# Group-normalised eight-head self-attention block with normalised output projection and residual

A Trainium2 kernel in raw Bass, and a series of changes to it. Each change is traced through the code, then its result is given.

For each of four batches the kernel group-normalises and channel-normalises the input, projects queries, keys and values for eight heads, runs softmax attention, normalises the result, projects it and adds the residual. A prologue fills the first head's buffers; then each head runs 32 units, each handling two 512-column score blocks, with the next head's projections placed beside them. The tensor engine writes eight PSUM banks: 0 to 2 for scores, 3 for projections and turns, 4 and 5 for the row-maximum pass and output projection, 6 for probabilities times values, 7 for small products. The scalar engine takes exponentials and high halves, the vector engine takes remainders, maxima and norms, gpsimd sums the probabilities, and the sync engine issues the DMAs. All order between engines comes from explicit semaphore counts that accumulate over units, heads and batches.

## The inputs

The reference program's inputs, by name, type and shape:

~~~text
x: float32 [4, 512, 64, 32]
L0_conv_w_qkv: float32 [512, 1536]
L0_conv_b_qkv: float32 [1536]
L0_conv_w_out: float32 [512, 512]
L0_conv_b_out: float32 [512]
L0_conv_gamma1: float32 [512]
L0_conv_beta1: float32 [512]
L0_conv_gamma2: float32 [512]
L0_conv_beta2: float32 [512]
~~~

## The kernel

This version passes the check below. Parts that the changes do not touch are left out, as marked.

~~~python
import concourse.bass as bass
from concourse import mybir
from contextlib import ExitStack
F32 = mybir.dt.float32
F32R = mybir.dt.float32r
ALU = mybir.AluOpType
ACT = mybir.ActivationFunctionType
AX = mybir.AxisListType
P = 128
BATCH, C, T = 4, 512, 2048
HEADS = 8
DH = C // HEADS
SCALE = float(DH) ** -0.5
EPS = 1e-5
GROUP = C // 32
NK = C // P
W = 512
NT = T // W
KB = T // P
UPB = KB // 2
UNITS = NT * UPB
LAG = 2
BANK_S = [0, 1, 2]
BANK_PROJ = 3
BANK_MX = [4, 5]
BANK_PV = 6
BANK_MISC = 7
AHEAD = UPB // 2
QK_PROJ = {4 * t + i: (t, i, 3) for t in range(NT) for i in range(3)}
V_PROJ = {16 + 2 * t + i: (t, i, 2) for t in range(NT) for i in range(2)}
V_TURN = [{16 + 2 * t: t for t in range(NT)},
          {24 + 2 * t: t for t in range(NT)}]
LOAD_WEIGHTS, SPLIT_QK, SPLIT_V = 16, 21, 23
NM_TURN = {UPB * n + AHEAD: n + 1 for n in range(NT)}
FOLD = {UPB * n + LAG: n - 1 for n in range(NT)}
LOAD_WO, LOAD_OB, SPLIT_WO, LOAD_Z = 1, 5, 10, 14
OUT_STATS = {UPB * t + LAG + 10: t for t in range(NT - 1)}
OUT_NORM = 21
OUT_EARLY = 2
OUT_TURN = {OUT_NORM + 1 + n: divmod(n, NK) for n in range(OUT_EARLY * NK)}
BANK_TURN = BANK_PROJ
BANK_OUT = BANK_MX
OPEN = 4
def max_steps(slot, u):
    n, s = divmod(2 * (u + AHEAD), 4 * NT)
    return [(*divmod(n + 1, NT), s + i) for i in range(2)] if n + 1 < NT or slot.has_next else []
def ended(plan, u):
    t, part, parts = plan.get(u - 1, (0, 0, 2))
    return t if part == parts - 1 else None
PRO_MX = 24
SLOT_MX = 4 * KB
BATCH_MX = SLOT_MX * HEADS
class Slot:
    def __init__(self, b, p, odd, last_pair=False, first=False):
        self.odd, self.first = odd, first
        self.has_next, self.has_pair = not (last_pair and odd), not last_pair
        self.h = b * HEADS + p * 2 + odd
# ... lines 58 to 64 left out
def opening(b):
    return [(Slot(b, 0, 0, first=True), u) for u in range(OPEN)]
def turn(b, p, last_pair=False):
    even, odd = Slot(b, p, 0, last_pair, first=True), Slot(b, p, 1, last_pair)
    units = [(even, u) for u in range(OPEN, UNITS)] + [(odd, u) for u in range(UNITS)]
    return units + ([] if last_pair else [(Slot(b, p + 1, 0), u) for u in range(OPEN)])
def program(nc, x, w_qkv, b_qkv, w_out, b_out, gamma1, beta1, gamma2, beta2, out):
# ... lines 72 to 75 left out
    z_dram = nc.dram_tensor("z_scratch", (BATCH, P, NK, T), F32, kind="Internal").ap()
    o_dram = nc.dram_tensor("o_scratch", (BATCH, T, C), F32, kind="Internal").ap()
    o_v = o_dram.rearrange("b (t p) c -> b p t c", p=P)
    ctx = ExitStack()
    with ctx:
        def sb(name, shape, dt=F32):
            return ctx.enter_context(nc.sbuf_tensor(name, shape, dt))
        def sem(name):
            return ctx.enter_context(nc.semaphore(name))
        with ExitStack() as shared:
            gb = shared.enter_context(nc.sbuf_tensor("gb", [P, NK, T], F32))
            xb = shared.enter_context(nc.sbuf_tensor("xb", [P, NK, T], F32))
        with ExitStack() as shared:
            ob = shared.enter_context(nc.sbuf_tensor("ob", [P, KB, C], F32))
# ... lines 90 to 100 left out
        with ExitStack() as shared:
            sq1 = shared.enter_context(nc.sbuf_tensor("sq1", [P, NK, W], F32))
# ... lines 103 to 143 left out
        ps = ctx.enter_context(nc.psum_tensor("ps", [P, 8, W], F32))
# ... lines 145 to 175 left out
        def _(sp):
# ... lines 177 to 179 left out
            def load_qk_weights(b_h, h):
                sp.wait_ge(qk_lo, h * NT)
                sp.wait_ge(wq_lo, h)
                for i in range(2):
# ... lines 184 to 187 left out
            def load_v_weights(b_p, pair):
                sp.wait_ge(vt_ready, pair * NT)
                sp.wait_ge(wv_lo, pair)
                col = b_p * P + 2 * C
                sp.dma_start(wv_raw[:, :, :], w_v[:, :, bass.ds(col, P)]).then_inc(wv_in, 16)
                sp.dma_start(b_v[:, :], b_qkv[bass.ds(col, P)].rearrange("(p o) -> p o", o=1)).then_inc(wv_in, 16)
# ... lines 194 to 198 left out
            def max_row(h, s, q):
                sp.wait_ge(nm_t_ready, h * NT + q + 1)
                sp.dma_start(q_lm[s][DH:DH + 1, q * W:(q + 1) * W].bitcast(F32).rearrange("o (a b) -> o a b", a=4),
                             nm_t[:, q % 2, :].bitcast(F32)).then_inc(row_in[q], 16)
            def store_heads(b, b_h, h, q):
                sp.wait_ge(o_ready, h * NT + q + 1)
                sp.dma_start(o_v[bass.ds(b, 1), :, q * 4:(q + 1) * 4, bass.ds(b_h * DH, DH)].rearrange("o p t c -> (o p) t c"),
                             o_st[:, q % 2, :, :]).then_inc(o_out[q % 2], 16)
            def beside_last(b, slot, u):
                if u == LOAD_WO:
                    sp.wait_ge(turn_full, slot.h * NT + NT)
                    sp.dma_start(wo_raw, wo_v).then_inc(wo_in, 16)
                if u == LOAD_OB:
                    sp.wait_ge(pv_done, slot.units)
                    for i in range(2):
                        sp.wait_ge(o_out[i], slot.stores)
                    for t in range(NT):
                        sp.dma_start(ob[:, t * 4:(t + 1) * 4, 0:C - DH],
                                     o_v[bass.ds(b, 1), :, t * 4:(t + 1) * 4, 0:C - DH].rearrange("o p t c -> (o p) t c")
                                     ).then_inc(ob_in[t], 16)
                if u == LOAD_Z:
                    sp.wait_ge(wo_lo, b + 1)
                    sp.wait_ge(z_out, b * (16 * NT) + 16 * NT)
                    for c in range(NK):
                        load_z(b, 0, c)
            def load_z(b, t, c):
                sp.dma_start(z_st[:, c, :],
                             z_dram[bass.ds(b, 1), :, c, t * W:(t + 1) * W].rearrange("o p t -> (o p) t")).then_inc(z_in[c], 16)
            def load_x(b, ahead):
                for k in range(NK):
                    sp.dma_start(xb[:, k, :], x_v[bass.ds(b + ahead, 1), :, k, :].rearrange("o p t -> (o p) t")).then_inc(x_in[k], 16)
            load_x(0, 0)
            def beside(b, p, slot, u):
                s, b_h = slot.odd, p * 2 + slot.odd
                if not slot.has_next:
                    beside_last(b, slot, u)
                if u in FOLD and not (slot.first and u == LAG) and (slot.has_next or FOLD[u] < 0):
                    q = FOLD[u]
                    store_heads(b, b_h + (-1 if q < 0 else 0), slot.h + (-1 if q < 0 else 0), q % NT)
                if u == LOAD_WEIGHTS and slot.has_pair:
                    load_qk_weights(b_h + 2, slot.h + 2)
                    if not slot.odd:
                        load_v_weights(p + 1, slot.pair + 1)
                t = ended(QK_PROJ, u)
                if t is not None and slot.has_next:
                    duplicate(slot.h + 1, 1 - s, t)
                if u in NM_TURN:
                    ahead, q = divmod(NM_TURN[u], NT)
                    if not ahead or slot.has_next:
                        max_row(slot.h + ahead, s ^ ahead, q)
            def batch(b, final=False):
                load_qk_weights(0, b * HEADS)
                load_v_weights(0, b * (HEADS // 2))
                for t in range(NT):
                    w = slice(t * W, (t + 1) * W)
                    sp.wait_ge(z_ready, b * NT + t + 1)
                    sp.dma_start(z_dram[bass.ds(b, 1), :, :, w].rearrange("o p k t -> (o p) k t"), xb[:, :, w]).then_inc(z_out, 16)
                for t in range(NT):
                    duplicate(b * HEADS, 0, t)
                load_qk_weights(1, b * HEADS + 1)
                h, units = b * HEADS, opening(b)
                sp.wait_ge(rows_set, b * 4 + 2)
                max_row(h, 0, 0)
                for slot, u in units:
                    beside(b, 0, slot, u)
                with sp.Fori(0, HEADS // 2 - 1) as p:
                    for i, (slot, u) in enumerate(turn(b, p)):
                        beside(b, p if i < 2 * UNITS - OPEN else p + 1, slot, u)
                for slot, u in turn(b, HEADS // 2 - 1, last_pair=True):
                    beside(b, HEADS // 2 - 1, slot, u)
                if not final:
                    sp.wait_ge(pv_done, b * (HEADS * UNITS) + HEADS * UNITS)
                    load_x(b, 1)
                def store_y(t, c):
                    n = t * NK + c
                    sp.wait_ge(y_ready, b * (NT * NK) + n + 1)
                    sp.dma_start(out_v[bass.ds(b, 1), :, c, t * W:(t + 1) * W].rearrange("o p t -> (o p) t"),
                                 z_st[:, c, :]).then_inc(y_out[c], 16)
                for t in range(NT):
                    for c in range(NK):
                        store_y(t, c)
                        if t + 1 < NT:
                            sp.wait_ge(y_out[c], b * (16 * NT) + 16 * (t + 1))
                            load_z(b, t + 1, c)
            with sp.Fori(0, BATCH - 1) as b:
                batch(b)
            batch(BATCH - 1, final=True)
            for c in range(NK):
                sp.wait_ge(y_out[c], BATCH * 16 * NT)
        @block.gpsimd
        def _(pool):
            for tile, value in ((ident, 0.0), (zero, 0.0), (ones, 1.0), (avg_c, 1.0 / C), (avg_g, 1.0 / GROUP)):
                nc.gpsimd.memset(tile[:, :], value).then_inc(const_set, 1)
            pool.wait_ge(const_set, 5)
            nc.gpsimd.affine_select(out=ident[:, :], in_=ident[:, :], compare_op=ALU.not_equal, fill=1.0, base=0,
                                    pattern=[[-1, P]], channel_multiplier=1).then_inc(const_ready, 1)
            groups = avg_g[:, :].rearrange("p (g i) -> p g i", i=GROUP)
            nc.gpsimd.affine_select(out=groups, in_=groups, compare_op=ALU.is_ge, fill=0.0, base=0,
                                    pattern=[[-GROUP, P // GROUP], [0, GROUP]], channel_multiplier=1).then_inc(const_set, 1)
            pool.wait_ge(const_set, 6)
            nc.gpsimd.affine_select(out=groups, in_=groups, compare_op=ALU.is_ge, fill=0.0, base=GROUP - 1,
                                    pattern=[[GROUP, P // GROUP], [0, GROUP]], channel_multiplier=-1).then_inc(const_ready, 1)
            def unit(slot, u):
                q, j = divmod(u, UPB)
                pool.wait_ge(e_ready, slot.units * 2 + (2 * u + 2))
                two = [probs[:, u % 2, i * W:(i + 1) * W] for i in range(2)]
                if j == 0:
                    if q > 1 or not slot.first:
                        pool.wait_ge(fold_full, slot.h * NT + (q - 1))
                    nc.gpsimd.tensor_tensor(acc[:, q % 2, :], two[0], two[1], ALU.add).then_inc(acc_ready, 1)
                else:
                    pool.wait_ge(acc_ready, slot.units + u)
                    nc.gpsimd.tensor_tensor(acc[:, q % 2, :], acc[:, q % 2, :], two[0], ALU.add).then_inc(acc_step, 1)
                    pool.wait_ge(acc_step, slot.h * (UNITS - NT) + (u - q))
                    nc.gpsimd.tensor_tensor(acc[:, q % 2, :], acc[:, q % 2, :], two[1], ALU.add).then_inc(acc_ready, 1)
            def batch(b, final=False):
                for t in range(NT):
                    w = slice(t * W, (t + 1) * W)
                    pool.wait_ge(xn_ready, b * NT + t + 1)
                    nc.gpsimd.tensor_tensor(xb[:, :, w], xb[:, :, w], gb[:, :, w], ALU.add).then_inc(z_ready, 1)
                for s in range(2):
                    if s == 0:
                        pool.wait_ge(z_ready, (b + 1) * NT)
                        pool.wait_ge(xl_ready, (b + 1) * NT)
                    else:
                        pool.wait_ge(z_out, (b + 1) * (16 * NT))
                    zeros, one = (c[DH:P, 0:1].to_broadcast([P - DH, T]) for c in (zero, ones))
                    nc.gpsimd.tensor_tensor(k_h1[s][DH:P, :], one, zeros, ALU.add).then_inc(rows_set, 1)
                    nc.gpsimd.tensor_tensor(q_lm[s][DH:P, :], zeros, zeros, ALU.add).then_inc(rows_set, 1)
                for slot, u in opening(b):
                    unit(slot, u)
                with pool.Fori(0, HEADS // 2 - 1) as p:
                    for slot, u in turn(b, p):
                        unit(slot, u)
                for slot, u in turn(b, HEADS // 2 - 1, last_pair=True):
                    unit(slot, u)
            with pool.Fori(0, BATCH - 1) as b:
                batch(b)
            batch(BATCH - 1, final=True)
        @block.scalar
        def _(act):
            def split_qk(h):
                act.wait_ge(wq_in, h * 64 + 64)
                act.wait_ge(qk_full, h * NT)
                nc.scalar.activation(wq_h[:, :, :], wq_raw[:, :, :], ACT.Copy).then_inc(wq_hi, 1)
            def split_v(pair):
                act.wait_ge(wv_in, pair * 32 + 32)
                act.wait_ge(v_full, pair * NT)
                nc.scalar.activation(wv_h[:, :, :], wv_raw[:, :, :], ACT.Copy).then_inc(wv_hi, 1)
            def qk_halves(h, s, t, free, bank=BANK_PROJ):
                act.wait_ge(pv_done, free)
                act.wait_ge(qk_full, h * NT + (t + 1))
                w = slice(t * W, (t + 1) * W)
                nc.scalar.activation(q_hh[s][0:DH, w], ps[0:DH, bank, :], ACT.Identity, bias=b_qk[0:DH, :])
                nc.scalar.activation(k_hl[s][0:DH, w], ps[DH:P, bank, :], ACT.Identity,
                                     bias=b_qk[DH:P, :]).then_inc(qk_hi, 1)
            def v_rows(pair, t, bank=BANK_PROJ):
                act.wait_ge(v_full, pair * NT + (t + 1))
                nc.scalar.activation(vt[:, t * W:(t + 1) * W], ps[:, bank, :], ACT.Identity,
                                     bias=b_v[:, :]).then_inc(vt_ready, 1)
            def v_halves(h, s, t, free, bank=BANK_PROJ):
                act.wait_ge(turn_full, h * NT + (t + 1))
                act.wait_ge(pv_done, free)
                src = ps[:, bank, :].rearrange("p (t c) -> p t c", c=P)[:, :, s * DH:(s + 1) * DH]
                nc.scalar.activation(v_hl[:, s, t * 4:(t + 1) * 4, 0:DH], src, ACT.Copy).then_inc(v_hi, 1)
            def max_columns(h, q):
                act.wait_ge(nm_full, h * NT + (q + 1))
                act.wait_ge(row_in[(q + 2) % NT], h * 16 if q < 2 else h * 16 + 16)
                nc.scalar.activation(nm_t[:, q % 2, :], ps[0:4, BANK_MISC, 0:P], ACT.Copy).then_inc(nm_t_ready, 1)
            def take_output(slot, q):
                act.wait_ge(pv_done, slot.units + (q + 1) * UPB)
                act.wait_ge(fold_full, slot.h * NT + q)
                nc.scalar.activation(ot[:, :], ps[:, BANK_PV, :], ACT.Copy).then_inc(ot_ready, 1)
            def unit(slot, u):
                s = slot.odd
                if u in FOLD and not (slot.first and u == LAG):
                    take_output(slot, FOLD[u])
                t = ended(QK_PROJ, u)
                if t is not None and slot.has_next:
                    qk_halves(slot.h + 1, 1 - s, t, slot.units)
                t = ended(V_PROJ, u)
                if t is not None and slot.has_pair and slot.odd:
                    v_rows(slot.pair + 1, t)
                if u - 1 in V_TURN[slot.odd] and slot.has_next:
                    v_halves(slot.h + 1, 1 - s, V_TURN[slot.odd][u - 1], slot.units)
                if u - 1 in NM_TURN:
                    ahead, q = divmod(NM_TURN[u - 1], NT)
                    if not ahead or slot.has_next:
                        max_columns(slot.h + ahead, q)
                if u == SPLIT_QK and slot.has_pair:
                    split_qk(slot.h + 2)
                if u == SPLIT_V and slot.has_pair and not slot.odd:
                    split_v(slot.pair + 1)
                act.wait_ge(pl_ready, slot.two_before(u))
                act.wait_ge(acc_ready, slot.two_before(u))
                for i in range(2):
                    act.wait_ge(s_ready, slot.units * 2 + (2 * u + i + 1))
                    e = nc.scalar.activation(probs[:, u % 2, i * W:(i + 1) * W], ps[:, BANK_S[(2 * u + i + 64 * s) % 3], :],
                                             ACT.Exp, scale=SCALE).then_inc(e_ready, 1)
                act.wait_ge(e_ready, slot.units * 2 + (2 * u + 2))
                act.wait_ge(pv_done, slot.two_before(u))
                nc.scalar.activation(ph[:, u % 2, :], probs[:, u % 2, :], ACT.Copy).then_inc(ph_ready, 1)
            def group_std(b, ahead):
                act.wait_ge(gn_dve, b * 4 + (4 * ahead + 3))
                nc.scalar.activation(gs[:, :], gv[:, :], ACT.Sqrt).then_inc(gn_std, 1)
            def output_std(b, t):
                act.wait_ge(ve2_ready, b * NT + t + 1)
                nc.scalar.activation(rs2[:, t * 4:(t + 1) * 4], rs2[:, t * 4:(t + 1) * 4], ACT.Sqrt).then_inc(std2_ready, 1)
            def output_hi(b, t, k):
                n = t * NK + k
                act.wait_ge(tr_ready, b * (NT * NK) + n + 1)
                if n > 1:
                    act.wait_ge(onl_ready, b * (NT * NK) + n - 1)
                nc.scalar.activation(on_st[n % 2], ps[:, BANK_TURN, :], ACT.Identity, scale=par[:, 2, k:k + 1],
                                     bias=par[:, 3, k:k + 1]).then_inc(aff_ready, 1)
                act.wait_ge(aff_ready, b * (NT * NK) + n + 1)
                nc.scalar.activation(xh[:, k, t * W:(t + 1) * W], on_st[n % 2], ACT.Copy).then_inc(onh_ready, 1)
            def beside_last(b, u):
                if u == SPLIT_WO:
                    act.wait_ge(wo_in, b * 16 + 16)
                    nc.scalar.activation(wo_h, wo_raw, ACT.Copy).then_inc(wo_hi, 1)
                if u == OUT_NORM:
                    for t in range(OUT_EARLY):
                        output_std(b, t)
                if u - 1 in OUT_TURN:
                    output_hi(b, *OUT_TURN[u - 1])
            act.wait_ge(par_in, 80)
            group_std(0, 0)
            def batch(b, final=False):
                for i in range(NT + 2):
                    t = i
                    if t < NT:
                        act.wait_ge(dev_ready, b * NT + t + 1)
                        if t > 1:
                            act.wait_ge(var_ready, b * NT + (t - 1))
# ... lines 434 to 454 left out
                for t in range(NT):
                    act.wait_ge(z_ready, b * NT + t + 1)
                    act.wait_ge(xl_ready, b * NT + t + 1)
                    qk_halves(b * HEADS, 0, t, b * (HEADS * UNITS), bank=t)
                for t in range(NT):
                    v_rows(b * (HEADS // 2), t, bank=4 + t)
                for t in range(NT):
                    v_halves(b * HEADS, 0, t, b * (HEADS * UNITS), bank=t)
                act.wait_ge(rows_set, (b + 1) * 4)
                split_qk(b * HEADS + 1)
                max_columns(b * HEADS, 0)
                for slot, u in opening(b):
                    unit(slot, u)
                with act.Fori(0, HEADS // 2 - 1) as p:
                    for slot, u in turn(b, p):
                        unit(slot, u)
                for slot, u in turn(b, HEADS // 2 - 1, last_pair=True):
                    if not slot.has_next:
                        beside_last(b, u)
                    unit(slot, u)
                take_output(Slot(b + 1, 0, 0), -1)
                output_std(b, 2)
                for n in range(2 * NK, NT * NK):
                    if n == 2 * NK + 2:
                        output_std(b, 3)
                    output_hi(b, *divmod(n, NK))
                if not final:
                    group_std(b, 1)
            with act.Fori(0, BATCH - 1) as b:
                batch(b)
            batch(BATCH - 1, final=True)
        @block.vector
        def _(dve):
            def split_qk(h):
                dve.wait_ge(wq_hi, h + 1)
                nc.vector.tensor_tensor(wq_l[:, :, :], wq_raw[:, :, :], wq_h[:, :, :], ALU.subtract).then_inc(wq_lo, 1)
            def split_v(pair):
                dve.wait_ge(wv_hi, pair + 1)
                nc.vector.tensor_tensor(wv_l[:, :, :], wv_raw[:, :, :], wv_h[:, :, :], ALU.subtract).then_inc(wv_lo, 1)
            def qk_remainders(h, s, t, bank=BANK_PROJ):
                dve.wait_ge(qk_hi, h * NT + t + 1)
                w = slice(t * W, (t + 1) * W)
                nc.vector.scalar_tensor_tensor(out=q_lm[s][0:DH, w], in0=ps[0:DH, bank, :], scalar=b_qk[0:DH, :],
                                               in1=q_hh[s][0:DH, w], op0=ALU.add, op1=ALU.subtract)
                nc.vector.scalar_tensor_tensor(out=k_hl[s][DH:P, w], in0=ps[DH:P, bank, :], scalar=b_qk[DH:P, :],
                                               in1=k_hl[s][0:DH, w], op0=ALU.add, op1=ALU.subtract).then_inc(qk_lo, 1)
            def v_remainders(h, s, t, bank=BANK_PROJ):
                dve.wait_ge(v_hi, h * NT + t + 1)
                src = ps[:, bank, :].rearrange("p (t c) -> p t c", c=P)[:, :, s * DH:(s + 1) * DH]
                nc.vector.tensor_tensor(v_hl[:, s, t * 4:(t + 1) * 4, DH:P], src, v_hl[:, s, t * 4:(t + 1) * 4, 0:DH],
                                        ALU.subtract).then_inc(v_lo, 1)
            def reduce_max(h, q, step, base, half, n):
                dve.wait_ge(mx_full, base + (n + 1))
                i, kc = divmod(step, NT)
                nc.vector.tensor_reduce(nm4[:, q % 2, i, kc:kc + 1], ps[:, BANK_MX[n % 2], :], op=ALU.max, axis=AX.X,
                                        negate=True).then_inc(mx_free[n % 2], 1)
                if step == 4 * NT - 1:
                    for parity in range(2):
                        dve.wait_ge(mx_free[parity], half + (n + 2 - parity) // 2)
                    nc.vector.tensor_reduce(nm[:, q % 2, :], nm4[:, q % 2, :, :], op=ALU.min, axis=AX.X).then_inc(nm_ready, 1)
            def take_fold(h, q, stores, direct=False):
                dve.wait_ge(fold_full, h * NT + (q + 1))
                src = ps[:, BANK_MISC, 0:4 * (DH + 1)].rearrange("p (t c) -> p t c", c=DH + 1)
# ... lines 518 to 522 left out
                nc.vector.tensor_tensor(dest, src[:, :, 0:DH],
                                        rden[:, :].rearrange("p (t o) -> p t o", o=1).to_broadcast([P, 4, DH]),
                                        ALU.mult).then_inc(o_ready, 1)
            def output_stats(b, t):
                dve.wait_ge(ob_in[t], b * 16 + 16)
                dve.wait_ge(o_ready, b * (HEADS * NT) + ((HEADS - 1) * NT + t + 1))
                for i in range(4 * t, 4 * t + 4):
                    nc.vector.bn_stats(bn2[:, i, :], ob[:, i, :]).then_inc(bn2_done, 1)
                dve.wait_ge(bn2_done, b * KB + 4 * t + 4)
                nc.vector.memset(carrier[:, :], 0.0)
                for i in range(4 * t, 4 * t + 4):
                    nc.vector.bn_aggr(mv2[:, i, :], bn2[:, i, :]).then_inc(mv2_done, 1)
                dve.wait_ge(mv2_done, b * KB + 4 * t + 4)
                nc.vector.tensor_scalar(rs2[:, 4 * t:4 * t + 4], mv2[:, 4 * t:4 * t + 4, 1], EPS, None,
                                        ALU.add).then_inc(ve2_ready, 1)
            def output_norm(b, t):
                r = rs2[:, 4 * t:4 * t + 4]
                dve.wait_ge(std2_ready, b * NT + t + 1)
                nc.vector.reciprocal(r, r).then_inc(inv2_ready, 1)
                dve.wait_ge(inv2_ready, b * NT + t + 1)
                for i in range(4 * t, 4 * t + 4):
                    on = nc.vector.tensor_scalar(ob[:, i, :], ob[:, i, :], mv2[:, i, 0:1], rs2[:, i:i + 1],
                                                 ALU.subtract, ALU.mult)
                on.then_inc(on_ready, 1)
            def output_lo(b, t, k):
                n = t * NK + k
                dve.wait_ge(onh_ready, b * (NT * NK) + n + 1)
                nc.vector.tensor_tensor(xl[:, k, t * W:(t + 1) * W], on_st[n % 2], xh[:, k, t * W:(t + 1) * W],
                                        ALU.subtract).then_inc(onl_ready, 1)
            def residual(b, t, c):
                n = t * NK + c
                dve.wait_ge(po_ready, b * (NT * NK) + n + 1)
                dve.wait_ge(z_in[c], b * (16 * NT) + 16 * (t + 1))
                nc.vector.scalar_tensor_tensor(out=z_st[:, c, :], in0=ps[:, BANK_OUT[n % 2], :], scalar=par[:, 4, c:c + 1],
                                               in1=z_st[:, c, :], op0=ALU.add, op1=ALU.add).then_inc(y_ready, 1)
            def beside_last(b, u):
                if u == SPLIT_WO:
                    dve.wait_ge(wo_hi, b + 1)
                    nc.vector.tensor_tensor(wo_l, wo_raw, wo_h, ALU.subtract).then_inc(wo_lo, 1)
                if u in OUT_STATS:
                    output_stats(b, OUT_STATS[u])
                if u == OUT_NORM:
                    for t in range(OUT_EARLY):
                        output_norm(b, t)
                if u - 1 in OUT_TURN:
                    output_lo(b, *OUT_TURN[u - 1])
            def channel_stats(b, ahead, k):
                dve.wait_ge(x_in[k], b * 16 + (ahead * 16 + 16))
                for t in range(NT):
                    nc.vector.bn_stats(bn[:, k, t, :], xb[:, k, t * W:(t + 1) * W]).then_inc(bn_done, 1)
# ... lines 573 to 586 left out
            def group_variance(b, ahead):
                dve.wait_ge(gn_sum, b * 2 + (ahead * 2 + 2))
                nc.vector.tensor_scalar(gv[:, :], ps[:, BANK_MISC, 0:NK], EPS, None, ALU.add).then_inc(gn_dve, 1)
            def group_scale(b, ahead):
                dve.wait_ge(gn_std, b + (ahead + 1))
                nc.vector.reciprocal(gs[:, :], gs[:, :]).then_inc(gn_dve, 1)
            def group_norm(b, ahead, k):
                dve.wait_ge(gn_dve, b * 4 + (ahead * 4 + 4))
                nc.vector.tensor_scalar(gb[:, k, :], xb[:, k, :], gm[:, k:k + 1], gs[:, k:k + 1], ALU.subtract,
                                        ALU.mult).then_inc(g_ready, 1)
            def unit(slot, u, b=None):
                s = slot.odd
                if u - 1 in FOLD and not (slot.first and u - 1 == LAG):
                    q = FOLD[u - 1]
                    if q < 0:
                        take_fold(slot.h - 1, NT - 1, slot.stores - 16 * NT // 2)
                    else:
                        take_fold(slot.h, q, slot.stores, direct=not slot.has_next)
                t = ended(QK_PROJ, u)
                if t is not None and slot.has_next:
                    qk_remainders(slot.h + 1, 1 - s, t)
                if u - 1 in V_TURN[slot.odd] and slot.has_next:
                    v_remainders(slot.h + 1, 1 - s, V_TURN[slot.odd][u - 1])
                if u == SPLIT_QK and slot.has_pair:
                    split_qk(slot.h + 2)
                if u == SPLIT_V and slot.has_pair and not slot.odd:
                    split_v(slot.pair + 1)
                for i, (ahead, q, step) in enumerate(max_steps(slot, u)):
                    reduce_max(slot.h + ahead, q, step, slot.mx, slot.mx_half, 2 * u + i)
                if not slot.has_next:
                    beside_last(b, u)
                dve.wait_ge(ph_ready, slot.units + (u + 1))
                dve.wait_ge(pv_done, slot.two_before(u))
                nc.vector.tensor_tensor(pl[:, u % 2, :], probs[:, u % 2, :], ph[:, u % 2, :],
                                        ALU.subtract).then_inc(pl_ready, 1)
# ... lines 622 to 624 left out
            for k in range(NK):
                channel_stats(0, 0, k)
            for step in (channel_moments, group_moments, group_variance, group_scale):
                step(0, 0)
            for k in range(NK):
                group_norm(0, 0, k)
            def batch(b, final=False):
                dve.wait_ge(g_ready, (b + 1) * NK)
                for i in range(NT + 3):
                    t = i
                    if t < NT:
                        dve.wait_ge(mean_ready, b * NT + t + 1)
                        w = gb[:, :, t * W:(t + 1) * W]
# ... lines 638 to 640 left out
                    if 0 <= t < NT:
                        r = rstd[:, 4 * t:4 * t + 4]
                        dve.wait_ge(var_ready, b * NT + t + 1)
                        nc.vector.tensor_scalar(r, ps[:, 6 + t % 2, 0:4], EPS, None, ALU.add).then_inc(veps_ready, 1)
                        dve.wait_ge(std_ready, b * NT + t + 1)
                        nc.vector.reciprocal(r, r).then_inc(inv_ready, 1)
# ... lines 647 to 658 left out
                    if 0 <= t:
                        w = slice(t * W, (t + 1) * W)
                        dve.wait_ge(xh_ready, b * NT + t + 1)
                        nc.vector.tensor_tensor(xl[:, :, w], gb[:, :, w], xh[:, :, w], ALU.subtract).then_inc(xl_ready, 1)
                    if i == 2:
                        split_qk(b * HEADS)
                    if i == 3:
                        split_v(b * (HEADS // 2))
                for t in range(NT):
                    dve.wait_ge(z_ready, b * NT + t + 1)
                    qk_remainders(b * HEADS, 0, t, bank=t)
                for t in range(NT):
                    v_remainders(b * HEADS, 0, t, bank=t)
                split_qk(b * HEADS + 1)
                for n in range(PRO_MX):
                    q, step = divmod(n, 16)
                    reduce_max(b * HEADS, q, step, b * BATCH_MX, b * (BATCH_MX // 2), n)
                for slot, u in opening(b):
                    unit(slot, u)
                with dve.Fori(0, HEADS // 2 - 1) as p:
                    for slot, u in turn(b, p):
                        unit(slot, u)
                for slot, u in turn(b, HEADS // 2 - 1, last_pair=True):
                    unit(slot, u, b)
                output_norm(b, 2)
                take_fold(b * HEADS + (HEADS - 1), NT - 1, 0, direct=True)
                output_stats(b, 3)
                for c in range(NK):
                    output_lo(b, 2, c)
                    if c == 1:
                        output_norm(b, 3)
                    residual(b, 0, c)
                for c in range(NK):
                    output_lo(b, 3, c)
                    residual(b, 1, c)
                    if not final:
                        channel_stats(b, 1, c)
                steps = [channel_moments, group_moments, group_variance, group_scale]
                for c in range(NK):
                    if not final:
                        steps[c](b, 1)
                    residual(b, 2, c)
                for c in range(NK):
                    if not final:
                        group_norm(b, 1, c)
                    residual(b, 3, c)
            with dve.Fori(0, BATCH - 1) as b:
                batch(b)
            batch(BATCH - 1, final=True)
        @block.tensor
        def _(pe):
            def project(w_h, w_l, t, part, parts, full, bank=BANK_PROJ):
                w = slice(t * W, (t + 1) * W)
                terms = [(a, k, x) for k in range(NK) for a, x in ((w_h, xh), (w_l, xh), (w_h, xl))]
                n = len(terms) // parts
                for i, (a, k, x) in enumerate(terms[part * n:(part + 1) * n], part * n):
                    last = nc.tensor.matmul(ps[:, bank, :], a[:, k, :], x[:, k, w], start=(i == 0),
                                            stop=(i == len(terms) - 1))
                if part == parts - 1:
                    last.then_inc(full, 1)
            def turn_v(h, pair, t, bank=BANK_PROJ):
                pe.wait_ge(vt_ready, pair * NT + (t + 1))
                for i in range(4):
                    last = nc.tensor.transpose(ps[:, bank, i * P:(i + 1) * P],
                                               vt[:, t * W + i * P:t * W + (i + 1) * P], ident[:, :])
                last.then_inc(turn_full, 1)
            def scores_for_max(h, s, q, step, half, n):
                i, kc = divmod(step, NT)
                if step == 0 and q == 0:
                    pe.wait_ge(dup_in, h * (32 * NT) + 32 * NT)
                    pe.wait_ge(qk_lo, h * NT + NT)
                pe.wait_ge(mx_free[n % 2], half + n // 2)
                qs = q * W + i * P
                nc.tensor.matmul(ps[:, BANK_MX[n % 2], :], q_hh[s][:, qs:qs + P], k_hl[s][:, kc * W:(kc + 1) * W],
                                 start=True, stop=True).then_inc(mx_full, 1)
            def turn_max(h, q):
                pe.wait_ge(nm_ready, h * NT + (q + 1))
                nc.tensor.matmul(ps[0:4, BANK_MISC, 0:P], nm[:, q % 2, :], ident[:, :], start=True, stop=True).then_inc(nm_full, 1)
            def fold_output(slot, q):
                pe.wait_ge(ot_ready, slot.h * NT + (q + 1))
                pe.wait_ge(acc_ready, slot.units + (q + 1) * UPB)
                for i in range(4):
                    o, w = i * (DH + 1), slice(i * P, (i + 1) * P)
                    nc.tensor.matmul(ps[:, BANK_MISC, o:o + DH], ot[:, w], fold[:, :], start=True, stop=True)
                    last = nc.tensor.matmul(ps[:, BANK_MISC, o + DH:o + DH + 1], acc[:, q % 2, w], ones[:, :],
                                            start=True, stop=True)
                last.then_inc(fold_full, 1)
            def probs_times_v(slot, u):
                q, j = divmod(u, UPB)
# ... lines 748 to 754 left out
                for i in range(2):
                    v = v_hl[:, s, 2 * j + i, :]
                    nc.tensor.matmul(ps[:, BANK_PV, :], v, ph[:, u % 2, i * W:(i + 1) * W], start=(j == 0 and i == 0), stop=False)
                    last = nc.tensor.matmul(ps[:, BANK_PV, :], v, pl[:, u % 2, i * W:(i + 1) * W], start=False,
                                            stop=(j == UPB - 1 and i == 1))
                last.then_inc(pv_done, 1)
            def scores(slot, u):
                q, j = divmod(u, UPB)
# ... lines 763 to 829 left out
            def project_out(b, t, c):
# ... lines 831 to 840 left out
                for k in range(NK):
                    nc.tensor.matmul(ps[:, BANK_OUT[n % 2], :], wo_h[:, k, cs], xh[:, k, w], start=(k == 0), stop=False)
                    nc.tensor.matmul(ps[:, BANK_OUT[n % 2], :], wo_l[:, k, cs], xh[:, k, w], start=False, stop=False)
                    last = nc.tensor.matmul(ps[:, BANK_OUT[n % 2], :], wo_h[:, k, cs], xl[:, k, w], start=False, stop=(k == NK - 1))
                last.then_inc(po_ready, 1)
            def group_sums(b, ahead, i):
                if i == 0:
# ... lines 848 to 850 left out
                else:
                    pe.wait_ge(gn_dve, b * 4 + (ahead * 4 + 2))
                nc.tensor.matmul(ps[:, BANK_MISC, 0:NK], avg_g[:, :], (mv[:, :, 0], gs[:, :])[i], start=True, stop=True).then_inc(gn_sum, 1)
            def beside_last(b, u):
                if u in OUT_TURN:
                    turn_outputs(b, *OUT_TURN[u])
# ... lines 857 to 860 left out
            def batch(b, final=False):
                pe.wait_ge(g_ready, b * NK + NK)
                def mean(t):
                    for k in range(NK):
                        last = nc.tensor.matmul(ps[:, t, :], avg_c[:, :], gb[:, k, t * W:(t + 1) * W], start=(k == 0), stop=(k == NK - 1))
                    last.then_inc(mean_ready, 1)
                for t in range(NT - 1):
                    mean(t)
                for i in range(NT + 1):
                    t = i
                    if t < NT:
# ... lines 872 to 874 left out
                        for j in range(4):
                            for k in range(NK):
                                last = nc.tensor.matmul(ps[:, 6 + t % 2, j:j + 1], sq[t % 2][:, k, j * P:(j + 1) * P], avg_c[:, 0:1],
                                                        start=(k == 0), stop=(k == NK - 1))
                        last.then_inc(var_ready, 1)
                    if t == 0:
                        mean(NT - 1)
                    t = i - 1
                    if 0 <= t:
                        pe.wait_ge(diag_ready, b * NT + t + 1)
                        nc.tensor.matmul(ps[:, 6 + t % 2, :], avg_c[:, :], diag[t], start=True, stop=True).then_inc(spread_ready, 1)
                pe.wait_ge(wq_lo, b * HEADS + 1)
                pe.wait_ge(wv_lo, b * (HEADS // 2) + 1)
                for t in range(NT):
                    pe.wait_ge(xl_ready, b * NT + t + 1)
                    project(wq_h, wq_l, t, 0, 1, qk_full, bank=t)
                    project(wv_h, wv_l, t, 0, 1, v_full, bank=4 + t)
                for t in range(NT):
                    pe.wait_ge(qk_lo, b * (HEADS * NT) + (t + 1))
                    turn_v(b * HEADS, b * (HEADS // 2), t, bank=t)
                for n in range(PRO_MX):
                    q, step = divmod(n, 16)
                    scores_for_max(b * HEADS, 0, q, step, b * (BATCH_MX // 2), n)
                    if n == 15:
                        turn_max(b * HEADS, 0)
                pe.wait_ge(rows_set, (b + 1) * 4)
                pe.wait_ge(v_lo, b * (HEADS * NT) + NT)
                for slot, u in opening(b):
# ... lines 903 to 907 left out
                    unit(slot, u)
                    if not slot.has_next:
                        beside_last(b, u)
                after = Slot(b + 1, 0, 0)
                for u in range(-LAG, 0):
                    probs_times_v(after, u)
                beside_out = {divmod(1 + n, NK): divmod(OUT_EARLY * NK + n, NK) for n in range((NT - OUT_EARLY) * NK)}
                for t in range(NT):
                    for c in range(NK):
                        if (t, c) in beside_out:
                            turn_outputs(b, *beside_out[t, c])
                        if not final and (t, c) == (2, 2):
                            group_sums(b, 1, 0)
# ... lines 921 to 928 left out
_INS = ["x", "L0_conv_w_qkv", "L0_conv_b_qkv", "L0_conv_w_out", "L0_conv_b_out", "L0_conv_gamma1", "L0_conv_beta1",
        "L0_conv_gamma2", "L0_conv_beta2"]
def kernel(**inputs):
# ... lines 932 to 937 left out
    for name in _INS:
        a = _np.ascontiguousarray(inputs[name])
        arrays[f"in_{name}_dram"] = a
        args.append(nc.dram_tensor(f"in_{name}_dram", a.shape, _mybir.dt.from_np(a.dtype), kind="ExternalInput").ap())
    args.append(nc.dram_tensor("out_0_dram", (4, 512, 64, 32), _mybir.dt.float32, kind="ExternalOutput").ap())
# ... lines 943 to 946 left out
~~~

## The check

Each version is built for the chip and then run in the instruction-level simulator with its race detector on. The run must end, and the outputs must be finite and agree with the reference within bounds. A version can fail by a data race (a PSUM bank conflict among them), a semaphore race, a deadlock, NaN or inf, wrong values, a read of memory that it has not written, or a refusal by the build. The simulator fills memory that was never written with NaN and refuses most reads of bytes that still belong to an earlier tile.

## Change 1, to the kernel above

~~~diff
--- before.py
+++ after.py
@@ -33,11 +33,12 @@
 LOAD_WEIGHTS, SPLIT_QK, SPLIT_V = 16, 21, 23
 NM_TURN = {UPB * n + AHEAD: n + 1 for n in range(NT)}
 FOLD = {UPB * n + LAG: n - 1 for n in range(NT)}
-LOAD_WO, LOAD_OB, SPLIT_WO, LOAD_Z = 1, 5, 10, 14
-OUT_STATS = {UPB * t + LAG + 10: t for t in range(NT - 1)}
-OUT_NORM = 21
-OUT_EARLY = 2
-OUT_TURN = {OUT_NORM + 1 + n: divmod(n, NK) for n in range(OUT_EARLY * NK)}
+LOAD_OB, SPLIT_WO, LOAD_Z = 5, 8, 12
+OUT_STATS = {UPB * t + LAG + 10: t for t in range(NT)}
+OUT_NORM = {UPB * t + LAG + 11: t for t in range(NT)}
+OUT_TURN = {UPB * t + LAG + 12 + k: (t, k) for t in range(NT) for k in range(NK)}
+OUT_LEFT = [step for u, step in OUT_TURN.items() if u >= UNITS]
+OUT_TURN_LATE = [OUT_TURN[UNITS - 1]] + OUT_LEFT
 BANK_TURN = BANK_PROJ
 BANK_OUT = BANK_MX
 OPEN = 4
@@ -205,9 +206,6 @@
                 sp.dma_start(o_v[bass.ds(b, 1), :, q * 4:(q + 1) * 4, bass.ds(b_h * DH, DH)].rearrange("o p t c -> (o p) t c"),
                              o_st[:, q % 2, :, :]).then_inc(o_out[q % 2], 16)
             def beside_last(b, slot, u):
-                if u == LOAD_WO:
-                    sp.wait_ge(turn_full, slot.h * NT + NT)
-                    sp.dma_start(wo_raw, wo_v).then_inc(wo_in, 16)
                 if u == LOAD_OB:
                     sp.wait_ge(pv_done, slot.units)
                     for i in range(2):
@@ -417,9 +415,8 @@
                 if u == SPLIT_WO:
                     act.wait_ge(wo_in, b * 16 + 16)
                     nc.scalar.activation(wo_h, wo_raw, ACT.Copy).then_inc(wo_hi, 1)
-                if u == OUT_NORM:
-                    for t in range(OUT_EARLY):
-                        output_std(b, t)
+                if u in OUT_NORM:
+                    output_std(b, OUT_NORM[u])
                 if u - 1 in OUT_TURN:
                     output_hi(b, *OUT_TURN[u - 1])
             act.wait_ge(par_in, 80)
@@ -473,11 +470,10 @@
                         beside_last(b, u)
                     unit(slot, u)
                 take_output(Slot(b + 1, 0, 0), -1)
-                output_std(b, 2)
-                for n in range(2 * NK, NT * NK):
-                    if n == 2 * NK + 2:
-                        output_std(b, 3)
-                    output_hi(b, *divmod(n, NK))
+                for step in OUT_TURN_LATE:
+                    if step == (NT - 1, 0):
+                        output_std(b, NT - 1)
+                    output_hi(b, *step)
                 if not final:
                     group_std(b, 1)
             with act.Fori(0, BATCH - 1) as b:
@@ -561,9 +557,8 @@
                     nc.vector.tensor_tensor(wo_l, wo_raw, wo_h, ALU.subtract).then_inc(wo_lo, 1)
                 if u in OUT_STATS:
                     output_stats(b, OUT_STATS[u])
-                if u == OUT_NORM:
-                    for t in range(OUT_EARLY):
-                        output_norm(b, t)
+                if u in OUT_NORM:
+                    output_norm(b, OUT_NORM[u])
                 if u - 1 in OUT_TURN:
                     output_lo(b, *OUT_TURN[u - 1])
             def channel_stats(b, ahead, k):
@@ -680,16 +675,21 @@
                         unit(slot, u)
                 for slot, u in turn(b, HEADS // 2 - 1, last_pair=True):
                     unit(slot, u, b)
-                output_norm(b, 2)
+                for step in OUT_TURN_LATE:
+                    if step[0] < NT - 1:
+                        output_lo(b, *step)
                 take_fold(b * HEADS + (HEADS - 1), NT - 1, 0, direct=True)
-                output_stats(b, 3)
+                output_stats(b, NT - 1)
+                residual(b, 0, 0)
+                output_norm(b, NT - 1)
+                residual(b, 0, 1)
+                output_lo(b, NT - 1, 0)
+                residual(b, 0, 2)
+                output_lo(b, NT - 1, 1)
+                residual(b, 0, 3)
+                output_lo(b, NT - 1, 2)
+                output_lo(b, NT - 1, 3)
                 for c in range(NK):
-                    output_lo(b, 2, c)
-                    if c == 1:
-                        output_norm(b, 3)
-                    residual(b, 0, c)
-                for c in range(NK):
-                    output_lo(b, 3, c)
                     residual(b, 1, c)
                     if not final:
                         channel_stats(b, 1, c)
@@ -911,7 +911,8 @@
                 after = Slot(b + 1, 0, 0)
                 for u in range(-LAG, 0):
                     probs_times_v(after, u)
-                beside_out = {divmod(1 + n, NK): divmod(OUT_EARLY * NK + n, NK) for n in range((NT - OUT_EARLY) * NK)}
+                beside_out = {(0, 1): OUT_LEFT[1], (0, 3): (3, 0), (1, 0): (3, 1), (1, 1): (3, 2), (1, 2): (3, 3)}
+                turn_outputs(b, *OUT_LEFT[0])
                 for t in range(NT):
                     for c in range(NK):
                         if (t, c) in beside_out:
~~~

The change respreads the last head's output statistics, normalisation, turns and tail residuals over new units and tail steps, moves `SPLIT_WO` and `LOAD_Z` earlier, and drops `LOAD_WO` with its branch. Two things are to be checked: whether `wo_in` reaches every count that the scalar engine's `beside_last` awaits, and whether the tail's `turn_outputs`, `output_hi` and `output_lo` take the same steps in an order that all engines' waits allow.

`SPLIT_WO` is 8, and there the scalar engine's `beside_last` runs `act.wait_ge(wo_in, b * 16 + 16)`, 16 in batch 0. That count of 16 per batch was supplied by `sp.dma_start(wo_raw, wo_v).then_inc(wo_in, 16)`, run once per batch beside the last head. The diff deletes it. The branches left in the sync engine's `beside_last` raise `ob_in[t]` and `z_in[c]`, so `wo_in` stays at 0.

The tail's counts agree: `turn_outputs` takes 10 + 1 + 5 steps, `output_hi` 9 + 7, `output_lo` 9 + 3 + 4, sixteen each. All of them lie beyond unit 8 of head 7.

The scalar engine calls `beside_last` before `unit(slot, u)`, so it stops with `e_ready` at 464: two for each of 7 × 32 + 8 units. Gpsimd needs 466 for unit 8. The vector engine's `SPLIT_WO` branch awaits `wo_hi`, which the blocked copy would raise. The sync engine awaits `wo_lo` at unit 12, which the vector engine would raise. Every chain ends at `wo_in`, and all engines stay parked.

Verdict: it deadlocks.

Result: the version deadlocked.

~~~text
DeadlockException: Deadlock detected!
simulate(): machine quiescent with 11 timeline(s) still parked — deadlock:
  The program has branches, so an instruction said to be still to come may never run.
  Core 0: ACT is stuck at I-5584 (Activation, kernel.py:417): wo_in (Sem173) is 0 and must be >= 16. Nothing found on this core adds to it.
  Core 0: DVE is stuck at I-10125 (TensorTensor, kernel.py:557): wo_hi (Sem174) is 0 and must be >= 1. ACT I-5584 (Activation, kernel.py:417) would add 1, but ACT is stuck at it; 1 more instruction would add to it.
  Core 0: SP is stuck at I-20498 (FusedRegOps, just before kernel.py:223): wo_lo (Sem175) is 0 and must be >= 1. DVE I-10125 (TensorTensor, kernel.py:557) would add 1, but DVE is stuck at it; 1 more instruction would add to it.
[cut]
~~~

## Change 2, to the kernel above

~~~diff
--- before.py
+++ after.py
@@ -48,6 +48,7 @@
     t, part, parts = plan.get(u - 1, (0, 0, 2))
     return t if part == parts - 1 else None
 PRO_MX = 24
+PRO_TURN = {1 + 3 * t: t for t in range(NT)}
 SLOT_MX = 4 * KB
 BATCH_MX = SLOT_MX * HEADS
 class Slot:
@@ -461,8 +462,8 @@
                 for t in range(NT):
                     v_halves(b * HEADS, 0, t, b * (HEADS * UNITS), bank=t)
                 act.wait_ge(rows_set, (b + 1) * 4)
+                max_columns(b * HEADS, 0)
                 split_qk(b * HEADS + 1)
-                max_columns(b * HEADS, 0)
                 for slot, u in opening(b):
                     unit(slot, u)
                 with act.Fori(0, HEADS // 2 - 1) as p:
@@ -667,12 +668,12 @@
                 for t in range(NT):
                     dve.wait_ge(z_ready, b * NT + t + 1)
                     qk_remainders(b * HEADS, 0, t, bank=t)
-                for t in range(NT):
-                    v_remainders(b * HEADS, 0, t, bank=t)
-                split_qk(b * HEADS + 1)
                 for n in range(PRO_MX):
                     q, step = divmod(n, 16)
                     reduce_max(b * HEADS, q, step, b * BATCH_MX, b * (BATCH_MX // 2), n)
+                    if n - 2 in PRO_TURN:
+                        v_remainders(b * HEADS, 0, PRO_TURN[n - 2], bank=PRO_TURN[n - 2])
+                split_qk(b * HEADS + 1)
                 for slot, u in opening(b):
                     unit(slot, u)
                 with dve.Fori(0, HEADS // 2 - 1) as p:
@@ -884,15 +885,18 @@
                         pe.wait_ge(diag_ready, b * NT + t + 1)
                         nc.tensor.matmul(ps[:, 6 + t % 2, :], avg_c[:, :], diag[t], start=True, stop=True).then_inc(spread_ready, 1)
                 pe.wait_ge(wq_lo, b * HEADS + 1)
-                pe.wait_ge(wv_lo, b * (HEADS // 2) + 1)
-                for t in range(NT):
-                    pe.wait_ge(xl_ready, b * NT + t + 1)
-                    project(wq_h, wq_l, t, 0, 1, qk_full, bank=t)
-                    project(wv_h, wv_l, t, 0, 1, v_full, bank=4 + t)
-                for t in range(NT):
-                    pe.wait_ge(qk_lo, b * (HEADS * NT) + (t + 1))
-                    turn_v(b * HEADS, b * (HEADS // 2), t, bank=t)
+                for t, v in ((0, 0), (1, 1), (2, None), (3, 2), (None, 3)):
+                    if t is not None:
+                        pe.wait_ge(xl_ready, b * NT + t + 1)
+                        project(wq_h, wq_l, t, 0, 1, qk_full, bank=t)
+                    if v == 0:
+                        pe.wait_ge(wv_lo, b * (HEADS // 2) + 1)
+                    if v is not None:
+                        project(wv_h, wv_l, v, 0, 1, v_full, bank=4 + v)
+                pe.wait_ge(vt_ready, b * (HEADS // 2 * NT) + 2)
                 for n in range(PRO_MX):
+                    if n in PRO_TURN:
+                        turn_v(b * HEADS, b * (HEADS // 2), PRO_TURN[n], bank=PRO_TURN[n])
                     q, step = divmod(n, 16)
                     scores_for_max(b * HEADS, 0, q, step, b * (BATCH_MX // 2), n)
                     if n == 15:
~~~

The change spreads the prologue's `turn_v` and `v_remainders` calls among the `PRO_MX` score steps, reorders the opening `project` calls, and moves `split_qk` later on two engines. Two things are to be checked: whether the `vt_ready` wait for 2 frees banks 4 and 5 before `scores_for_max` writes them, and whether `turn_v` writes bank `t` only after every q/k read of it has finished.

`v_rows` for `t` reads bank `4 + t` and then adds one to `vt_ready`, in the order 0 to 3. Each batch adds 4 pairs × 4 = 16, the stride `HEADS // 2 * NT`. A count of 2 past the base therefore means banks 4 and 5 have been read, and only these are `BANK_MX`. Bank 7 is written by `turn_max` at `n == 15`, after `turn_v` for `t` = 3 at `n` = 10 has awaited the fourth `vt_ready`.

The old per-`t` wait on `qk_lo` is gone, but `scores_for_max` at `n` = 0 awaits `h * NT + NT`, all four counts, before the first `turn_v` at `n` = 1. Each count follows the vector reads of bank `t`, which await `qk_hi` after the scalar reads.

`v_remainders` for `t` runs at step 3 + 3t, behind `turn_v` at 1 + 3t, and `v_halves` between them needs only `turn_full` and the `pv_done` counts of earlier batches. `max_columns` needs `turn_max`, hence reduction 15; the vector engine's `split_qk` awaits `wq_hi` only after reduction 23. No wait looks forward, and `v_lo` reaches its 4.

Verdict: it passes the check.

Result: the version passed the check.

## Change 3, to the kernel above

~~~diff
--- before.py
+++ after.py
@@ -48,6 +48,7 @@
     t, part, parts = plan.get(u - 1, (0, 0, 2))
     return t if part == parts - 1 else None
 PRO_MX = 24
+PRO_TURN = {1 + 3 * t: t for t in range(NT)}
 SLOT_MX = 4 * KB
 BATCH_MX = SLOT_MX * HEADS
 class Slot:
@@ -461,8 +462,8 @@
                 for t in range(NT):
                     v_halves(b * HEADS, 0, t, b * (HEADS * UNITS), bank=t)
                 act.wait_ge(rows_set, (b + 1) * 4)
+                max_columns(b * HEADS, 0)
                 split_qk(b * HEADS + 1)
-                max_columns(b * HEADS, 0)
                 for slot, u in opening(b):
                     unit(slot, u)
                 with act.Fori(0, HEADS // 2 - 1) as p:
@@ -667,12 +668,12 @@
                 for t in range(NT):
                     dve.wait_ge(z_ready, b * NT + t + 1)
                     qk_remainders(b * HEADS, 0, t, bank=t)
-                for t in range(NT):
-                    v_remainders(b * HEADS, 0, t, bank=t)
-                split_qk(b * HEADS + 1)
                 for n in range(PRO_MX):
                     q, step = divmod(n, 16)
                     reduce_max(b * HEADS, q, step, b * BATCH_MX, b * (BATCH_MX // 2), n)
+                    if n - 2 in PRO_TURN:
+                        v_remainders(b * HEADS, 0, PRO_TURN[n - 2], bank=PRO_TURN[n - 2])
+                split_qk(b * HEADS + 1)
                 for slot, u in opening(b):
                     unit(slot, u)
                 with dve.Fori(0, HEADS // 2 - 1) as p:
~~~

The change interleaves the vector engine's prologue `v_remainders` with its `reduce_max` steps, moves its `split_qk` behind them, and puts `max_columns` before `split_qk` on the scalar engine. Two things are to be checked: whether banks 0 to 3 keep the turned values until `v_remainders` has read them, and whether the waits on `mx_free`, `nm_full` and `wq_hi` form no cycle in the new order.

The tensor engine issues its four `turn_v` calls into banks 0 to 3, then 24 `scores_for_max` into banks 4 and 5, with `turn_max` into bank 7 after `n` = 15. Its next waits, on `rows_set` and then `pe.wait_ge(v_lo, b * (HEADS * NT) + NT)`, stand ahead of `opening(b)`. `PRO_TURN` has keys 1, 4, 7 and 10, so `v_remainders` runs at `n` = 3, 6, 9 and 12 and supplies those four counts. Each awaits `v_hi`, so the scalar read of the bank comes first. Banks 0 to 3 keep the turned values until both readers are done.

Score `n` awaits `mx_free[n % 2]` at `half + n // 2`, given by reduction `n - 2`. The inserted `v_remainders` await only `v_halves`, whose `turn_full` counts come from turns issued before score 0. So the reductions keep pace with the scores.

`max_columns` awaits `nm_full` from `turn_max`, which awaits `nm_ready` from reduction 15. Only afterwards does the scalar `split_qk` raise `wq_hi`. The vector engine awaits that count after reduction 23, so nothing needed for `nm_full` stands behind it, and no circle forms.

Verdict: it passes the check.

Result: the version passed the check.
